# A change to a kernel

A Trainium2 kernel in raw Bass. Each change is traced through the code before it is run; then its result is given, and at the end why.

## The inputs

The reference program's inputs, by name, type and shape:

~~~text
x: float32 [2, 64, 1024]
ctx_4096: float32 [2, 1024, 1024]
L0_xattn_x1_scale: float32 [1]
L0_xattn_x1_zp: float32 [1]
L0_xattn_x2_scale: float32 [1]
L0_xattn_x2_zp: float32 [1]
L0_attn_wq: float32 [1024, 1024]
L0_attn_bq: float32 [1024]
L0_attn_wk: float32 [1024, 256]
L0_attn_bk: float32 [256]
L0_attn_wv: float32 [1024, 256]
L0_attn_bv: float32 [256]
L0_ffn_A: float32 [64, 16, 1024]
L0_ffn_B: float32 [64, 1024, 16]
L0_ffn_Wr: float32 [64, 1024]
L1_xattn_affine_w: float32 [16]
L1_xattn_affine_b: float32 [1]
L1_attn_Wq: float32 [1024, 1024]
L1_attn_Wk: float32 [1024, 256]
L1_attn_Wv: float32 [1024, 256]
L1_attn_Wo: float32 [1024, 1024]
L1_ffn_route_w: float32 [8, 1024]
L1_ffn_A: float32 [8, 16, 1024]
L1_ffn_Bw: float32 [8, 1024, 16]
~~~

## The kernel

This version passes the check below. Parts that the changes do not touch are left out, as marked.

~~~python
from contextlib import ExitStack
import numpy as np
import concourse.bass as bass
from concourse import mybir
F32 = mybir.dt.float32
BF16 = mybir.dt.bfloat16
U32 = mybir.dt.uint32
ALU = mybir.AluOpType
ACT = mybir.ActivationFunctionType
AX = mybir.AxisListType
P = 128
NB = 2
S = 64
D = 1024
KT = D // P
HALF = 512
H, KV, DH = 32, 8, 32
DKV = KV * DH
NPTS = 1024
NN = 16
TILES = NB * NPTS // P
PTP = 64
KROWS = 24
LO, HI = 128, 8
EXPERTS, RANK = 64, 16
EXP1 = 8
SCALING0 = 2.0
QMAX = 255.0
QMID = 128.0
MAGIC = 12582912.0
EPS = 1e-5
ATTN_SCALE = float(1.0 / np.sqrt(np.float32(DH)))
LOWEST = -3.0e38
U8 = mybir.dt.uint8
PAIRS = TILES // 2
GROUPS = ((0, 8), (8, 12), (12, 14), (14, 16))
LOW_BANK = (7, 7, 4, 5)
MASKED = -1.0e30
NORM_OF = (0, 1, 2, 4, 5)
C_ID, C_COS, C_SIN, C_MASK, C_IOTA, C_PCOL, C_SELJ, C_SELK = 0, 128, 160, 192, 256, 264, 265, 273
C_ALL = 289
def shape_constants():
# ... lines 43 to 48 left out
    c[:, C_COS:C_COS + DH] = np.tile(np.cos(ang), (1, 2))
# ... lines 50 to 59 left out
def build(nc, A, out):
    with ExitStack() as ctx:
        sems = {}
        def sem(name):
            if name not in sems:
                sems[name] = ctx.enter_context(nc.semaphore(name))
            return sems[name]
        def sb(name, shape, dt=F32):
            return ctx.enter_context(nc.sbuf_tensor(name, shape, dt))
        ring = sb("ring", [P, 4 * 2048])
        arc = sb("arc", [P, 8192])
        ard = sb("ard", [P, 8192])
        are = sb("are", [P, 12288])
        x = sb("x", [P, D])
        xn = sb("xn", [P, D])
        xnT = sb("xnT", [P, D])
        bufX = sb("bufX", [P, 2048])
        bufY = sb("bufY", [P, 2048])
        bufZ = sb("bufZ", [P, 1280])
        vsb = sb("vsb", [P, NB, DKV])
        hi_mask = sb("hi_mask", [P, TILES * NN, HI], U8)
        knn_d = sb("knn_d", [P, NPTS])
        knn_rows = sb("knn_rows", [P, 2 * NPTS])
        wrT = sb("wrT", [P, KT, EXPERTS])
        cst = sb("cst", [P, C_ALL])
        scal = sb("scal", [P, 24])
        sc2 = sb("sc2", [P, 16])
        stats = sb("stats", [P, 4, 6])
        mv = sb("mv", [P, 2])
        rstd = sb("rstd", [P, 3])
        smx = sb("smx", [P, H])
        sden = sb("sden", [P, H])
        v8 = sb("v8", [P, 4, 8])
        idx = sb("idx", [P, TILES, NN], U32)
        lo_part = sb("lo_part", [P, TILES * NN], U32)
        lof = sb("lof", [P, TILES * NN])
        hi_part = sb("hi_part", [P, TILES * NN], U32)
        loT = sb("loT", [P, len(GROUPS), P], BF16)
        rt = sb("rt", [P, 6 * EXPERTS])
        tbl = bufZ[:, 0:192].rearrange("p (t c) -> p t c", t=3)
        tpart = sb("tpart", [P, 3, 64], BF16)
# ... lines 101 to 106 left out
        cosb = cst[:, C_COS:C_COS + DH]
        sinb = cst[:, C_SIN:C_SIN + DH]
        maskb = cst[:, C_MASK:C_MASK + S]
        iota8 = cst[:, C_IOTA:C_IOTA + HI]
        pcol = cst[:, C_PCOL:C_PCOL + 1]
        s1, z1, s2, z2 = (scal[:, i:i + 1] for i in range(4))
        r1, r2, d1, d2, ss = (sc2[:, i:i + 1] for i in range(5))
        pair = [ctx.enter_context(nc.psum_tensor(n, [P, NPTS], F32)) for n in ("dist_ps", "pair1", "pair2", "pair3")]
        dist_ps = pair[0]
        bank = [pair[i // 2][:, (i % 2) * HALF:(i % 2 + 1) * HALF] for i in range(8)]
        c2 = arc[:, :].bitcast(BF16).rearrange("p (b k n) -> p b k n", b=NB, k=KT)
        BT = arc[:, :].rearrange("p (c n) -> p c n", c=KT)
        Wo = arc[:, :].rearrange("p (k n) -> p k n", k=KT)
        AT = ard[:, :].rearrange("p (k n) -> p k n", k=KT)
# ... lines 121 to 123 left out
        LOb = [are[:, 0:8192].bitcast(BF16), ring[:, :].bitcast(BF16)]
# ... lines 125 to 134 left out
        PT = bufX[:, :].rearrange("p (r c m) -> p r c m", r=4, c=4)
# ... lines 136 to 146 left out
        def layer_weights(l):
            if l == 0:
                return (lambda k, h: W0[:, k, h * HALF:(h + 1) * HALF], lambda k: W0[:, k, D:D + DKV],
                        lambda k: W0[:, k, D + DKV:D + 2 * DKV])
            return (lambda k, h: Wq1[:, k, h * HALF:(h + 1) * HALF], lambda k: Wkv1[:, k, 0:DKV],
                    lambda k: Wkv1[:, k, DKV:2 * DKV])
        ctx_v = A["ctx_4096"].rearrange("b (k p) n -> b p k n", p=P)
        out_v = out.rearrange("b s d -> (b s) d")
        xy_scratch = nc.dram_tensor("xy_scratch", (5, 2 * NB, NPTS), BF16, kind="Internal").ap()
        sq_scratch = nc.dram_tensor("sq_scratch", (3, NB, NPTS), BF16, kind="Internal").ap()
        lo_scratch = nc.dram_tensor("lo_scratch", (NB, P, P), BF16, kind="Internal").ap()
        block = ctx.enter_context(nc.Block())
        @block.sync
        def _(sp):
            def load(dst, src, name):
                sp.dma_start(dst, src).then_inc(sem(name), 16)
# ... lines 163 to 165 left out
            def load_ctx(i):
                if i >= 4:
                    sp.wait_ge(sem("c2_ready"), i - 3)
                b, kp = i // 4, i % 4
                load(slot[i % 4].rearrange("p (k n) -> p k n", k=2), ctx_v[b, :, 2 * kp:2 * kp + 2, :], f"ld_ctx{i}")
# ... lines 171 to 174 left out
            sp.dma_start(sq_scratch.rearrange("t r (p i) -> p (t r) i", p=PTP),
                         sqp.rearrange("p t (b i) -> p (t b) i", b=NB)).then_inc(sem("parts_out"), 16)
            load_ctx(1)
            sp.wait_ge(sem("knn_rows_set"), 2)
            sp.wait_ge(sem("parts_out"), 32)
            xy = xy_scratch.rearrange("t (c b) n -> (t c) b n", c=2)
            for r in range(3):
# ... lines 182 to 190 left out
            for i in range(4):
                sp.wait_ge(sem("c2_ready"), 5 + i)
                load(slot[i].rearrange("p (c n) -> p c n", c=2),
                     A["L0_ffn_A"].rearrange("(c k) r d -> (k r) c d", c=KT)[:, 2 * i:2 * i + 2, :], f"ld_a{i}")
            for i in range(4):
                sp.wait_ge(sem("prep_filled"), 4 * i + 4)
                load(slot[i].rearrange("p (k n) -> p k n", k=16),
                     A["L0_ffn_B"].rearrange("k (p i) r -> p k (i r)", i=8)[:, 16 * i:16 * i + 16, :], f"ld_b{i}")
            sp.wait_ge(sem("qkv_done"), 1)
            load(a1raw, A["L1_ffn_A"].rearrange("e r d -> (e r) d"), "ld_f1")
            load(b1raw.rearrange("p k i r -> p k (i r)"), A["L1_ffn_Bw"].rearrange("k (p i) r -> p k (i r)", i=8), "ld_f1")
            load(rwraw, A["L1_ffn_route_w"], "ld_f1")
            def low_rows(i):
                t0, t1 = GROUPS[i]
                b, r = t0 // 8, slice((t0 % 8) * NN, (t0 % 8) * NN + (t1 - t0) * NN)
                sp.wait_ge(sem("loT_ready"), i + 1)
                sp.dma_start(lo_scratch[b, r, :], loT[0:(t1 - t0) * NN, i, :]).then_inc(sem("flat_done"), 16)
                sp.wait_ge(sem("flat_done"), 16 * (i + 1))
                sp.wait_ge(sem("prep_filled"), 24 + 8 * b)
                for q in range(t0 // 2, t1 // 2):
                    c = q % 4
                    load(LOb[b][:, 4096 * c:4096 * c + 4096],
                         lo_scratch[b, 32 * c:32 * c + 32, :].rearrange("p n -> (p n)").partition_broadcast(P), f"row_done{q}")
            low_rows(0)
            sp.wait_ge(sem("h0_filled"), 2)
            load(Wq1, A["L1_attn_Wq"].rearrange("(k p) n -> p k n", p=P), "ld_wq")
            for i in range(1, len(GROUPS)):
                low_rows(i)
            sp.wait_ge(sem("f1_filled"), 5)
            load(Wkv1[:, :, 0:DKV], A["L1_attn_Wk"].rearrange("(k p) n -> p k n", p=P), "ld_wk")
            load(Wkv1[:, :, DKV:2 * DKV], A["L1_attn_Wv"].rearrange("(k p) n -> p k n", p=P), "ld_wv")
            sp.wait_ge(sem("ffn0_filled"), 2)
            load(Wo, A["L1_attn_Wo"].rearrange("(k p) n -> p k n", p=P), "ld_wo")
            for h in range(2):
                sp.wait_ge(sem("out_ready"), h + 1)
                sp.dma_start(out_v[:, h * HALF:(h + 1) * HALF], xout[:, h * HALF:(h + 1) * HALF]).then_inc(sem("stored"), 16)
            sp.wait_ge(sem("stored"), 32)
        @block.tensor
        def _(pe):
            mm, tp = nc.tensor.matmul, nc.tensor.transpose
            def dist(t):
                b, u, n4 = t // 8, (t // 4) % 2, t % 4
                if t == 0:
                    pe.wait_ge(sem("ld_knn"), 8 * 16)
                if t:
                    pe.wait_ge(sem("dist_free"), t)
                q = knn_L[:, b, :].rearrange("r (u i n) -> r u n i", u=2, n=4)[:, u, n4, :]
                for h in range(2):
                    m = mm(bank[h][:, :], q, knn_R[:, b, h * HALF:(h + 1) * HALF], start=True, stop=True)
                m.then_inc(sem("dist_ready"), 1)
            def transpose_x(n):
                for h in range(2):
                    pe.wait_ge(sem("xn_ready"), 2 * NORM_OF[n] + h + 1)
                    for k in range(4 * h, 4 * h + 4):
                        m = tp(bank[2 + h][:, (k % 4) * P:(k % 4 + 1) * P], xn[:, k * P:(k + 1) * P], ident)
                    m.then_inc(sem("xnT_filled"), 1)
# ... lines 247 to 261 left out
            def preps(first, n, banks, at=()):
                for i in range(n):
                    if i in at:
                        dist(at[i])
                    if i >= len(banks):
                        pe.wait_ge(sem("prep_evac"), first + i - len(banks) + 1)
                    prep(first + i, banks[i % len(banks)])
            def transpose_q(l):
                pe.wait_ge(sem("rope_done"), 3 * l + 2)
                for h in range(2):
                    for c in range(4):
                        m = tp(bank[2 + h][:, c * P:(c + 1) * P], bufX[:, (4 * h + c) * P:(4 * h + c + 1) * P], ident)
                    m.then_inc(sem("qT_filled"), 1)
            def transpose_k(l):
                pe.wait_ge(sem("rope_done"), 3 * l + 3)
                for a in range(2):
                    m = tp(bank[6][:, a * P:(a + 1) * P], bufX[:, D + a * P:D + (a + 1) * P], ident)
                m.then_inc(sem("kT_filled"), 1)
            def qkv(l, at):
                wq, wk, wv = layer_weights(l)
                groups = [(bank[4], lambda k: wq(k, 0), 0, HALF, "q_filled", "ld_wq"),
                          (bank[5], lambda k: wq(k, 1), HALF, HALF, "q_filled", "ld_wq"),
                          (bank[6][:, 0:DKV], wk, D, DKV, "k_filled", "ld_wk"),
                          (bank[7][:, 0:DKV], wv, D + DKV, DKV, "qkv_done", "ld_wv")]
                for g, (o, w, k0, n, filled, loaded) in enumerate(groups):
                    if l == 0:
                        mm(o, onesr[:, :], bias[:, k0:k0 + n], start=True, stop=False)
                    pe.wait_ge(sem(loaded), 16 * (l + 1))
                    for k in range(KT):
                        if (g, k) in at:
                            dist(at[g, k])
                        if l and (g, k) == (3, 0):
                            transpose_q(l)
                        if l and (g, k) == (3, 5):
                            transpose_k(l)
                        m = mm(o, xnTk[:, k, :], w(k), start=(l == 1 and k == 0), stop=(k == KT - 1))
                    m.then_inc(sem(filled), 1)
            def transpose_low(i):
                t0, t1 = GROUPS[i]
                pe.wait_ge(sem("lo_ready"), i + 1)
                tp(bank[LOW_BANK[i]][0:(t1 - t0) * NN, 0:P], lof[:, t0 * NN:t1 * NN], ident).then_inc(sem("loT_filled"), 1)
            def transpose_heads(n):
                pe.wait_ge(sem("heads_ready"), n + 1)
                for i in range(4):
                    c = 4 * (i // 2) + 2 * n + i % 2
                    m = tp(bank[6 + n][:, i * P:(i + 1) * P], xn[:, c * P:(c + 1) * P], ident)
                m.then_inc(sem("oT_filled"), 1)
            def attention(l, at, prep_a, prep_b):
                qkv(l, at)
                if prep_a:
                    pe.wait_ge(sem("ld_wr"), 16)
                    for k in range(KT):
                        m = tp(bank[4][:, k * EXPERTS:(k + 1) * EXPERTS], wrraw[:, k * P:(k + 1) * P],
                               ident[0:EXPERTS, 0:EXPERTS])
                    m.then_inc(sem("wrT_filled"), 1)
                    preps(*prep_a, {2: 7})
                    pe.wait_ge(sem("prep_evac"), prep_a[0] + prep_a[1])
                if l == 0:
                    transpose_q(l)
                    transpose_k(l)
                pe.wait_ge(sem("qkT_ready"), 3 * (l + 1))
                def scores(r):
                    for a in range(2):
                        for j in range(4):
                            for b in range(NB):
                                m = mm(bank[2 + r][S * b:S * b + S, (4 * a + j) * S:(4 * a + j + 1) * S],
                                       qT[32 * r:32 * r + 32, 4 * a + j, S * b:S * b + S],
                                       kTt[32 * r:32 * r + 32, a, S * b:S * b + S], start=True, stop=True)
                    m.then_inc(sem("scores_filled"), 1)
                def probs_transposed(r):
                    pe.wait_ge(sem("probs_ready"), 4 * l + r + 1)
                    for c in range(4):
                        m = tp(bank[2 + r][:, c * P:(c + 1) * P], bufY[:, r * HALF + c * P:r * HALF + (c + 1) * P], ident)
                    m.then_inc(sem("PT_filled"), 1)
                if l == 0:
                    dist(8)
                for r in range(3):
                    scores(r)
                if l == 0:
                    scores(3)
                    pe.wait_ge(sem("v_ready"), 4)
                    preps(*prep_b, {4: 9})
                    probs_transposed(0)
                    pe.wait_ge(sem("prep_evac"), prep_b[0] + prep_b[1])
                else:
                    probs_transposed(0)
                    scores(3)
                pe.wait_ge(sem("v_ready"), 4 * (l + 1))
                for r in range(4):
                    if r < 3:
                        probs_transposed(r + 1)
                    pe.wait_ge(sem("PT_ready"), 4 * l + r + 1)
                    for c in range(4):
                        g = 4 * (c // 2) + r
                        o = (2 * g + c % 2) * DH
                        for dup in range(2):
                            for b in range(NB):
                                m = mm(bank[(2 if r // 2 else 6) + dup][S * b:S * b + S, o:o + DH],
                                       PT[S * dup:S * dup + S, r, c, S * b:S * b + S],
                                       vsb[S * dup:S * dup + S, b, g * DH:(g + 1) * DH], start=True, stop=True)
                    if r % 2:
                        m.then_inc(sem("attn_filled"), 1)
                    if l and r == 2:
                        transpose_heads(0)
                    if l == 0 and r == 0:
                        dist(10)
            pe.wait_ge(sem("ld_cst"), 16)
            dist(0)
            transpose_x(0)
# ... lines 371 to 449 left out
                pe.wait_ge(sem("onehot_ready"), p + 1)
                if p >= 4:
                    pe.wait_ge(sem("picked"), p - 3)
# ... lines 453 to 459 left out
            R = bufY[:, 0:D].rearrange("p (u m j) -> p u j m", u=2, j=4)
            for u in range(2):
                pe.wait_ge(sem("picked"), PAIRS if u else PAIRS - 2)
# ... lines 463 to 483 left out
            pe.wait_ge(sem("wh_ready"), 1)
            tp(bank[7][:, 0:P], xn[:, 0:P], ident).then_inc(sem("whT_filled"), 1)
            pe.wait_ge(sem("whT_ready"), 1)
            for h in range(2):
                mm(bank[4 + h][:, :], xnTk[:, 0, :], BT1.rearrange("p (i q) -> p i q", i=8)[:, :, 64 * h:64 * h + 64],
                   start=True, stop=True).then_inc(sem("ffn1_filled"), 1)
        @block.scalar
        def _(act):
            cp = nc.scalar.copy
            def scale_ctx(i):
                act.wait_ge(sem(f"ld_ctx{i}"), 16)
                nc.scalar.activation(slot[i % 4], slot[i % 4], ACT.Relu, bias=z2, scale=r2)\
                    .then_inc(sem("ctx_scaled"), 1)
            def permute(u):
                if u < 8:
                    if u % 2 == 0:
                        act.wait_ge(sem(f"ld_b{u // 2}"), 16)
                    src = slot[u // 2][:, 1024 * (u % 2):1024 * (u % 2) + 1024].rearrange("p (k i r) -> p i k r", k=8, i=8)
                else:
                    src = b1raw.rearrange("p k i r -> p i k r")
                cp(permuted[u].rearrange("p (i k r) -> p i k r", i=8, k=8), src).then_inc(sem("perm_ready"), 1)
            def evac_preps(first, n, banks):
                for i in range(n):
                    g, bk = first + i, banks[i % len(banks)]
                    act.wait_ge(sem("prep_filled"), g + 1)
                    s, j = (g // 4) % 4, g % 4
                    if g < 16:
                        dst = AT[:, 2 * j:2 * j + 2, 256 * s:256 * s + 256]
                        src = bank[bk][:, :].rearrange("p (k n) -> p k n", k=2)
                    else:
                        dst = BT[:, 2 * s + j // 2, (j % 2) * HALF:(j % 2 + 1) * HALF]
                        src = bank[bk][:, :]
                    cp(dst, src).then_inc(sem("prep_evac"), 1)
            def attention(l, prep_a, prep_b):
                if prep_a:
                    act.wait_ge(sem("wrT_filled"), 1)
                    cp(wrT[:, :, :].rearrange("p k e -> p (k e)"), bank[4][:, :]).then_inc(sem("wrT_ready"), 1)
                    evac_preps(*prep_a)
                def evac_v():
                    act.wait_ge(sem("qkv_done"), l + 1)
                    for b in range(NB):
                        for dup in range(2):
                            cp(vsb[S * dup:S * dup + S, b, :], bank[7][S * b:S * b + S, 0:DKV]).then_inc(sem("v_ready"), 1)
                if l == 0:
                    evac_v()
                for h in range(2):
                    act.wait_ge(sem("qT_filled"), 2 * l + h + 1)
                    cp(bufZ[:, h * HALF:(h + 1) * HALF], bank[2 + h][:, :]).then_inc(sem("qkT_ready"), 1)
                act.wait_ge(sem("kT_filled"), l + 1)
                cp(bufZ[:, D:D + 2 * P], bank[6][:, 0:2 * P]).then_inc(sem("qkT_ready"), 1)
                if l:
                    evac_v()
                def exponentials(r):
                    act.wait_ge(sem("scores_shifted"), 4 * l + r + 1)
                    p = bufY[:, r * HALF:(r + 1) * HALF]
                    nc.scalar.activation(p, p, ACT.Exp, scale=ATTN_SCALE).then_inc(sem("probs_ready"), 1)
                def evac_probs(r):
                    act.wait_ge(sem("PT_filled"), 4 * l + r + 1)
                    cp(bufX[:, r * HALF:(r + 1) * HALF], bank[2 + r][:, :]).then_inc(sem("PT_ready"), 1)
                exponentials(0)
                exponentials(1)
                if l == 0:
                    exponentials(2)
                    evac_preps(*prep_b)
                    exponentials(3)
                    for r in range(4):
                        evac_probs(r)
                else:
                    for r in range(2):
                        evac_probs(r)
                        exponentials(2 + r)
                    evac_probs(2)
                    evac_probs(3)
            def load(dst, src, name):
                act.dma_start(dst, src).then_inc(sem(name), 16)
            load(x[:, :], A["x"].rearrange("b s d -> (b s) d"), "ld_x")
            for i, n in enumerate(("L0_xattn_x1_scale", "L0_xattn_x1_zp", "L0_xattn_x2_scale", "L0_xattn_x2_zp")):
# ... lines 561 to 564 left out
            for n, (o, w) in (("L0_attn_bq", (0, D)), ("L0_attn_bk", (D, DKV)), ("L0_attn_bv", (D + DKV, DKV))):
                load(bufY[0:1, o:o + w], A[n].unsqueeze(0), "ld_bias")
            act.wait_ge(sem("scal_ready"), 5)
            scale_ctx(0)
            scale_ctx(1)
            act.wait_ge(sem("c1T_ones"), 1)
            for h in range(2):
                act.wait_ge(sem("xnT_filled"), h + 1)
                for b in range(NB):
                    src = bank[2 + h][:, :].rearrange("p (k m) -> p k m", k=4)[:, :, S * b:S * b + S]
                    cp(c1T[:, 4 * h:4 * h + 4, b, S * b:S * b + S], src).then_inc(sem("xnT_ready"), 1)
            for i in range(2, 8):
                scale_ctx(i)
            for b in range(NB):
                act.wait_ge(sem("xattn0_filled"), b + 1)
                o, s = S * b, S * (1 - b)
                for h in range(2):
                    nc.scalar.activation(bufX[o:o + S, h * HALF:(h + 1) * HALF], bank[4 + 2 * b + h][s:s + S, :],
                                         ACT.Copy, scale=sc2[s:s + S, 2:3]).then_inc(sem("colsum_ready"), 1)
            act.wait_ge(sem("xattn0_filled"), 2)
            def evac_stage(n):
                for h in range(2):
                    act.wait_ge(sem("xnT_filled"), 2 * n + h + 1)
                    cp(xnT[:, h * HALF:(h + 1) * HALF], bank[2 + h][:, :]).then_inc(sem("xnT_ready"), 1)
            evac_stage(1)
            attention(0, (0, 8, (2, 3)), (8, 8, (6, 7)))
            for u in range(4):
                permute(u)
            evac_preps(16, 8, (4, 5))
            evac_stage(2)
            def evac_low(i):
                n = (GROUPS[i][1] - GROUPS[i][0]) * NN
                act.wait_ge(sem("loT_filled"), i + 1)
                cp(loT[0:n, i, :], bank[LOW_BANK[i]][0:n, 0:P]).then_inc(sem("loT_ready"), 1)
            evac_low(0)
            act.wait_ge(sem("route_top"), 1)
            nc.scalar.activation(rt[:, 256:320], rt[:, 0:64], ACT.Exp, bias=rstd[:, 2:3]).then_inc(sem("route_exp"), 1)
            for u in range(4, 8):
# ... lines 603 to 605 left out
            for h in range(2):
                act.wait_ge(sem("hgT_filled"), h + 1)
                cp(xnT[:, h * HALF:(h + 1) * HALF], bank[2 + h][:, :]).then_inc(sem("hgT_ready"), 1)
            act.wait_ge(sem("ld_f1"), 48)
            permute(8)
            evac_low(2)
            evac_low(3)
            act.wait_ge(sem("dist_ready"), TILES)
            for h in range(2):
                act.wait_ge(sem("f1_filled"), h + 1)
                cp(w1T[:, 4 * h:4 * h + 4, EXP1:EXP1 + P], bank[2 + h][:, :].rearrange("p (k n) -> p k n", k=4))\
                    .then_inc(sem("f1_evac"), 1)
            act.wait_ge(sem("tile_done"), TILES)
            for h in range(2):
                act.wait_ge(sem("f1_filled"), h + 3)
                cp(BT1[:, h * HALF:(h + 1) * HALF], bank[4 + h][:, :]).then_inc(sem("f1_evac"), 1)
            act.wait_ge(sem("f1_filled"), 5)
            cp(w1T[:, :, 0:EXP1], bank[7][:, 0:KT * EXP1].rearrange("p (k n) -> p k n", k=KT)).then_inc(sem("f1_evac"), 1)
            evac_stage(3)
            attention(1, None, None)
            for h in range(2):
                act.wait_ge(sem("oT_filled"), h + 1)
                cp(xnT[:, :].rearrange("p (a n m) -> p n a m", a=2, n=2)[:, h],
                   bank[6 + h][:, :].rearrange("p (a m) -> p a m", a=2)).then_inc(sem("oT_ready"), 1)
            evac_stage(4)
            act.wait_ge(sem("whT_filled"), 1)
            cp(xnTk[:, 0, :], bank[7][:, 0:P]).then_inc(sem("whT_ready"), 1)
        @block.vector
        def _(dve):
            v = nc.vector
            chain = [0]
            def link(ins):
                chain[0] += 1
                ins.then_inc(sem("dve_chain"), 1)
                dve.wait_ge(sem("dve_chain"), chain[0])
            def statistics(h, view=None):
                return v.bn_stats(stats[:, h, :], x[:, h * HALF:(h + 1) * HALF] if view is None else view)
            def normalise(n, meanwhile=None, parts=2):
                v.bn_aggr(mv[:, :], stats[:, 0:parts, :]).then_inc(sem("stats_ready"), 1)
                if meanwhile:
                    meanwhile()
                dve.wait_ge(sem("rstd_ready"), n + 1)
                for h in range(2):
                    c = slice(h * HALF, (h + 1) * HALF)
                    ins = v.tensor_scalar(xn[:, c], x[:, c], mv[:, 0:1], rstd[:, 0:1], ALU.subtract, ALU.mult)
                    if n:
                        ins.then_inc(sem("xn_ready"), 1)
                return ins
            def first_max(t):
                dve.wait_ge(sem("dist_ready"), t + 1)
                v.max(v8[:, 0, :], dist_ps[:, :]).then_inc(sem("max_done"), 1)
            def first_index(t):
                dve.wait_ge(sem("max_done"), 2 * t + 1)
                v.max_index(idx[:, t, 0:8], v8[:, 0, :], dist_ps[:, :])
            def take_out(t):
                if t:
                    dve.wait_ge(sem("tile_done"), t)
                v.match_replace(knn_d[:, :], v8[:, 0, :], dist_ps[:, :], LOWEST).then_inc(sem("dist_free"), 1)
            def second_max(t):
                dve.wait_ge(sem("dist_free"), t + 1)
                v.max(v8[:, 1, :], knn_d[:, :]).then_inc(sem("max_done"), 1)
            def second_index(t):
                dve.wait_ge(sem("max_done"), 2 * t + 2)
                v.max_index(idx[:, t, 8:16], v8[:, 1, :], knn_d[:, :]).then_inc(sem("tile_done"), 1)
            def advance(t):
                second_max(t)
                first_max(t + 1)
                second_index(t)
                first_index(t + 1)
                take_out(t + 1)
            def index_parts(i):
                t0, t1 = GROUPS[i]
                c = slice(t0 * NN, t1 * NN)
                ib = idx[:, t0:t1, :].rearrange("p t k -> p (t k)")
                dve.wait_ge(sem("tile_done"), t1)
                v.tensor_scalar(lo_part[:, c], ib, LO - 1, None, ALU.bitwise_and)
                link(v.tensor_scalar(hi_part[:, c], ib, 7, None, ALU.logical_shift_right))
                v.tensor_copy(lof[:, c], lo_part[:, c]).then_inc(sem("lo_ready"), 1)
                n = (t1 - t0) * NN
                v.tensor_tensor(hi_mask[:, c, :], hi_part[:, c].unsqueeze(2).to_broadcast([P, n, HI]),
                                iota8.unsqueeze(1).to_broadcast([P, n, HI]), ALU.is_equal).then_inc(sem("hi_mask_set"), 1)
            def onehot(q):
                b, c = q // 4, q % 4
                dve.wait_ge(sem(f"row_done{q}"), 16)
                a = LOb[b][:, 4096 * c:4096 * c + 4096]
                v.tensor_scalar(a, a, pcol, None, ALU.is_equal).then_inc(sem("onehot_ready"), 1)
            def round_ctx(i):
                dve.wait_ge(sem("ctx_scaled"), i + 1)
                v.tensor_scalar(slot[i % 4], slot[i % 4], QMAX, MAGIC, ALU.min, ALU.add).then_inc(sem("ctx_rounded"), 1)
            def rope(src, lo, g):
                hd, nr = DH // 2, src.shape[1] // (g * DH)
                ps = src.rearrange("p (r j d) -> p r j d", j=g, d=DH)
                flat, prod = bufX[:, lo:lo + nr * g * DH], bufZ[:, lo:lo + nr * g * DH]
                dst = flat.rearrange("p (j r d) -> p r j d", j=g, d=DH)
                a = prod.rearrange("p (j r d) -> p r j d", j=g, d=DH)
                def table(t, w):
                    return t.unsqueeze(1).unsqueeze(1).to_broadcast([P, nr, g, w])
                v.tensor_tensor(a, ps, table(cosb, DH), ALU.mult)
                v.tensor_tensor(dst[:, :, :, 0:hd], ps[:, :, :, hd:DH], table(sinb[:, 0:hd], hd), ALU.mult)
                link(v.tensor_tensor(dst[:, :, :, hd:DH], ps[:, :, :, 0:hd], table(sinb[:, hd:DH], hd), ALU.mult))
                v.tensor_tensor(flat, flat, prod, ALU.add).then_inc(sem("rope_done"), 1)
            def attention(l, mid, late):
                for h in range(2):
                    dve.wait_ge(sem("q_filled"), 2 * l + h + 1)
                    rope(bank[4 + h], h * HALF, 4)
                    for t in mid[h]:
                        advance(t)
                dve.wait_ge(sem("k_filled"), l + 1)
                rope(bank[6][:, 0:DKV], D, 1)
                for t in mid[2]:
                    advance(t)
                sdv = sden[:, :].rearrange("p (a r j) -> p r a j", a=2, r=4)
                for r in range(4):
                    dve.wait_ge(sem("scores_filled"), 4 * l + r + 1)
                    ps = bank[2 + r][:, :].rearrange("p (c m) -> p c m", c=8)
                    pd = bufY[:, r * HALF:(r + 1) * HALF].rearrange("p (c m) -> p c m", c=8)
                    mx = rt[:, 8 * r:8 * r + 8]
                    if l:
                        link(v.tensor_tensor(pd, ps, maskb.unsqueeze(1).to_broadcast([P, 8, S]), ALU.add))
                        ps = pd
                    link(v.tensor_reduce(mx, ps, AX.X, ALU.max))
# ... lines 727 to 732 left out
                            first_max(8)
                        elif r == 2:
                            second_index(7)
                        else:
                            first_index(8)
                            take_out(8)
                if late:
                    index_parts(0)
                    advance(late[0])
                for r in range(4):
                    dve.wait_ge(sem("probs_ready"), 4 * l + r + 1)
                    ins = v.tensor_reduce(sdv[:, r], bufY[:, r * HALF:(r + 1) * HALF].rearrange("p (a j m) -> p a j m", a=2, j=4),
                                          AX.X, ALU.add)
                link(ins)
                link(v.reciprocal(smx[:, :], sden[:, :]))
                for t in late[1:]:
                    advance(t)
                for n in range(2):
                    dve.wait_ge(sem("attn_filled"), 2 * l + n + 1)
                    rd = smx[:, :].rearrange("p (a n g u) -> p n a g u", a=2, n=2, g=4)[:, n]
                    ov = xn[:, :].rearrange("p (a n g u d) -> p n a g u d", a=2, n=2, g=4, u=2)[:, n]
                    for u in range(2):
                        b = bank[(2 if n else 6) + u].rearrange("p (a n g d) -> p n a g d", a=2, n=2, g=4)[:, n]
                        for a in range(2):
                            ins = v.tensor_tensor(ov[:, a, :, u, :], b[:, a], rd[:, a, :, u].unsqueeze(2).to_broadcast([P, 4, DH]),
                                                  ALU.mult)
                    if l:
                        ins.then_inc(sem("heads_ready"), 1)
                    else:
                        link(ins)
                        xs, xh = (t[:, :].rearrange("p (a n m) -> p n a m", a=2, n=2)[:, n] for t in (x, xn))
                        link(v.tensor_tensor(xs, xs, xh, ALU.add))
                        for a in range(2):
                            ins = v.bn_stats(stats[:, 2 * n + a, :], xs[:, a])
                if l == 0:
# ... lines 768 to 779 left out
            def quantiser():
                dve.wait_ge(sem("ld_scal"), 64)
                v.reciprocal(sc2[:, 0:1], s1).then_inc(sem("scal_ready"), 1)
                v.reciprocal(sc2[:, 1:2], s2).then_inc(sem("scal_ready"), 1)
                v.tensor_scalar(sc2[:, 2:3], z1, -1.0, QMID, ALU.mult, ALU.add).then_inc(sem("scal_ready"), 1)
                v.tensor_scalar(sc2[:, 3:4], z2, -1.0, QMID, ALU.mult, ALU.add).then_inc(sem("scal_ready"), 1)
                v.tensor_tensor(sc2[:, 4:5], s1, s2, ALU.mult).then_inc(sem("scal_ready"), 1)
                dve.wait_ge(sem("scal_ready"), 5)
            dve.wait_ge(sem("ld_x"), 16)
# ... lines 789 to 792 left out
            link(v.tensor_scalar(xn[:, :], xn[:, :], 0.0, QMAX, ALU.max, ALU.min))
            v.tensor_scalar(xn[:, :], xn[:, :], MAGIC, MAGIC + QMID, ALU.add, ALU.subtract).then_inc(sem("xn_ready"), 2)
            dve.wait_ge(sem("xn_ready"), 2)
            def sums():
                link(v.tensor_reduce(sc2[:, 5:6], xn[:, :], AX.X, ALU.add))
                link(v.scalar_tensor_tensor(out=sc2[:, 6:7], in0=d1, scalar=float(D), in1=sc2[:, 5:6], op0=ALU.mult, op1=ALU.add))
                link(v.tensor_tensor(sc2[:, 7:8], sc2[:, 6:7], d2, ALU.mult))
# ... lines 800 to 845 left out
            link(v.match_replace(s1_, v8[:, 2, :], s, LOWEST))
            v.tensor_scalar(rstd[:, 2:3], v8[:, 2, 0:1], -1.0, None, ALU.mult).then_inc(sem("route_top"), 1)
            link(v.max(v8[:, 3, :], s1_))
            link(v.match_replace(s2_, v8[:, 3, :], s1_, LOWEST))
# ... lines 850 to 863 left out
                    .then_inc(sem("hg_ready"), 1)
                if h == 0:
                    index_parts(1)
                advance(12 + h)
            index_parts(2)
            advance(14)
            second_max(TILES - 1)
            second_index(TILES - 1)
            index_parts(3)
            onehot(0)
            for h in range(2):
                dve.wait_ge(sem("ffn0_filled"), h + 1)
                xv = x[:, :].rearrange("p (q i) -> p i q", i=8)[:, 4 * h:4 * h + 4, :]
                ins = v.scalar_tensor_tensor(out=xv, in0=bank[6 + h][:, :].rearrange("p (i q) -> p i q", i=4),
                                             scalar=sc2[:, 11:12], in1=xv, op0=ALU.mult, op1=ALU.add)
                link(ins)
                ins = statistics(h, xv)
            link(ins)
            normalise(3)
            onehot(1)
            onehot(2)
            onehot(3)
            dve.wait_ge(sem("table_filled"), 1)
            link(v.tensor_copy(tbl[:, 0, :].rearrange("p (b h j) -> p h b j", b=NB, h=HI),
                               bank[6][:, 0:64].rearrange("p (h b j) -> p h b j", h=HI, b=NB)))
            link(v.tensor_copy(tpart[:, 0, :], tbl[:, 0, :]))
            link(v.tensor_tensor(tbl[:, 1, :], tbl[:, 0, :], tpart[:, 0, :], ALU.subtract))
            link(v.tensor_copy(tpart[:, 1, :], tbl[:, 1, :]))
            link(v.tensor_tensor(tbl[:, 2, :], tbl[:, 1, :], tpart[:, 1, :], ALU.subtract))
            v.tensor_copy(tpart[:, 2, :], tbl[:, 2, :]).then_inc(sem("table_ready"), 1)
            R = bufY[:, 0:D].rearrange("p (u b n k j) -> p u b n k j", u=2, b=NB, n=4, k=NN)
            def pick(p):
                b, u, n4 = p // 4, (p // 2) % 2, 2 * (p % 2)
                to = R[:, u, b, n4:n4 + 2, :, :].rearrange("p n k j -> p (n k) j")
                got = pair[p % 4][:, :].rearrange("p (m h j) -> p m h j", h=HI, j=4)
                at = hi_mask[:, 2 * NN * p:2 * NN * (p + 1), :]
                dve.wait_ge(sem("gather_filled"), p + 1)
                for h in range(HI):
                    ins = v.copy_predicated(to, at[:, :, h:h + 1].to_broadcast([P, 2 * NN, 4]), got[:, :, h, :])
                    if h < HI - 1:
                        link(ins)
                ins.then_inc(sem("picked"), 1)
            dve.wait_ge(sem("hi_mask_set"), len(GROUPS))
            for p in range(PAIRS):
                pick(p)
                if p < 4:
                    onehot(4 + p)
            for h in range(2):
                dve.wait_ge(sem("mixed_filled"), h + 1)
                xs = x[:, h * HALF:(h + 1) * HALF]
                ins = v.scalar_tensor_tensor(out=xs, in0=bank[h][:, :], scalar=scal[:, 20:21], in1=xs, op0=ALU.add, op1=ALU.add)
                link(ins)
                ins = statistics(h)
            link(ins)
            normalise(4)
            attention(1, [[], [], []], [])
# ... lines 920 to 934 left out
            v.tensor_tensor(xn[:, 0:P].rearrange("p (e r) -> p e r", r=RANK),
                            bank[6][:, EXP1:EXP1 + P].rearrange("p (e r) -> p e r", r=RANK),
                            rt[:, 16:24].unsqueeze(2).to_broadcast([P, EXP1, RANK]), ALU.mult).then_inc(sem("wh_ready"), 1)
            for h in range(2):
                dve.wait_ge(sem("ffn1_filled"), h + 1)
                xv, xo = (t[:, h * HALF:(h + 1) * HALF].rearrange("p (q i) -> p i q", i=8) for t in (x, xout))
                v.tensor_tensor(xo, bank[4 + h][:, :].rearrange("p (i q) -> p i q", i=8), xv, ALU.add)\
                    .then_inc(sem("out_ready"), 1)
        @block.gpsimd
        def _(pool):
            g = nc.gpsimd
            g.memset(knn_L[:, :, :], 1.0).then_inc(sem("knn_rows_set"), 1)
            g.memset(knn_R[:, :, :], 1.0).then_inc(sem("knn_rows_set"), 1)
            g.memset(onesr[:, :], 1.0).then_inc(sem("ones_set"), 1)
            g.memset(rstd[:, 1:2], -0.5).then_inc(sem("ones_set"), 1)
            g.memset(c1T[:, :, :, :].rearrange("p k b m -> p (k b m)"), 1.0).then_inc(sem("c1T_ones"), 1)
            def power(n):
                pool.wait_ge(sem("stats_ready"), n + 1)
                g.tensor_scalar(veps[:, :], mv[:, 1:2], EPS, None, ALU.add).then_inc(sem("veps_ready"), 1)
                pool.wait_ge(sem("veps_ready"), n + 1)
                g.tensor_tensor(rstd[:, 0:1], veps[:, :], rstd[:, 1:2], ALU.pow).then_inc(sem("rstd_ready"), 1)
            power(0)
            for i in range(8):
                pool.wait_ge(sem("ctx_rounded"), i + 1)
                b, kp = i // 4, i % 4
                g.tensor_scalar(c2[:, b, 2 * kp:2 * kp + 2, :].rearrange("p k n -> p (k n)"), slot[i % 4], 1.0,
                                -(MAGIC + QMID), ALU.mult, ALU.add).then_inc(sem("c2_ready"), 1)
            for n in range(1, 6):
                power(n)
_INS = ["x", "ctx_4096", "L0_xattn_x1_scale", "L0_xattn_x1_zp", "L0_xattn_x2_scale", "L0_xattn_x2_zp",
        "L0_attn_wq", "L0_attn_bq", "L0_attn_wk", "L0_attn_bk", "L0_attn_wv", "L0_attn_bv",
        "L0_ffn_A", "L0_ffn_B", "L0_ffn_Wr", "L1_xattn_affine_w", "L1_xattn_affine_b",
        "L1_attn_Wq", "L1_attn_Wk", "L1_attn_Wv", "L1_attn_Wo", "L1_ffn_route_w", "L1_ffn_A", "L1_ffn_Bw"]
def kernel(**inputs):
    import concourse.bacc as bacc
    from concourse.bass_utils import run_bass_kernel_spmd
    nc = bacc.Bacc("TRN2", target_bir_lowering=False, num_devices=1)
    arrays, args = {}, {}
    for name in _INS + ["consts"]:
        a = shape_constants() if name == "consts" else np.ascontiguousarray(inputs[name])
        arrays[f"in_{name}"] = a
        args[name] = nc.dram_tensor(f"in_{name}", a.shape, mybir.dt.from_np(a.dtype), kind="ExternalInput").ap()
    out = nc.dram_tensor("out", (NB, S, D), F32, kind="ExternalOutput").ap()
# ... lines 978 to 981 left out
~~~

## The check

Each version is built for the chip and then run in the instruction-level simulator with its race detector on. The run must end, and the outputs must be finite and agree with the reference within bounds. A version can fail by a data race, a semaphore race, a deadlock, NaN or inf, wrong values, a read of memory that it has not written, or a refusal by the build. The simulator fills memory that was never written with NaN and refuses most reads of bytes that still belong to an earlier tile.

## Change 1, to the kernel above

~~~diff
--- before.py
+++ after.py
@@ -16,6 +16,8 @@
 HALF = 512
 H, KV, DH = 32, 8, 32
 DKV = KV * DH
+VW = DH + 1
+OW = DH + 2
 NPTS = 1024
 NN = 16
 TILES = NB * NPTS // P
@@ -76,7 +78,7 @@
         bufX = sb("bufX", [P, 2048])
         bufY = sb("bufY", [P, 2048])
         bufZ = sb("bufZ", [P, 1280])
-        vsb = sb("vsb", [P, NB, DKV])
+        vsb = sb("vsb", [P, NB, KV, VW])
         hi_mask = sb("hi_mask", [P, TILES * NN, HI], U8)
         knn_d = sb("knn_d", [P, NPTS])
         knn_rows = sb("knn_rows", [P, 2 * NPTS])
@@ -87,8 +89,7 @@
         stats = sb("stats", [P, 4, 6])
         mv = sb("mv", [P, 2])
         rstd = sb("rstd", [P, 3])
-        smx = sb("smx", [P, H])
-        sden = sb("sden", [P, H])
+        rden = sb("rden", [P, 4, 8])
         v8 = sb("v8", [P, 4, 8])
         idx = sb("idx", [P, TILES, NN], U32)
         lo_part = sb("lo_part", [P, TILES * NN], U32)
@@ -220,6 +221,7 @@
             load(Wkv1[:, :, 0:DKV], A["L1_attn_Wk"].rearrange("(k p) n -> p k n", p=P), "ld_wk")
             load(Wkv1[:, :, DKV:2 * DKV], A["L1_attn_Wv"].rearrange("(k p) n -> p k n", p=P), "ld_wv")
             sp.wait_ge(sem("ffn0_filled"), 2)
+            sp.wait_ge(sem("picked"), PAIRS - 2)
             load(Wo, A["L1_attn_Wo"].rearrange("(k p) n -> p k n", p=P), "ld_wo")
             for h in range(2):
                 sp.wait_ge(sem("out_ready"), h + 1)
@@ -310,6 +312,7 @@
                 qkv(l, at)
                 if prep_a:
                     pe.wait_ge(sem("ld_wr"), 16)
+                    pe.wait_ge(sem("qk_copied"), 1)
                     for k in range(KT):
                         m = tp(bank[4][:, k * EXPERTS:(k + 1) * EXPERTS], wrraw[:, k * P:(k + 1) * P],
                                ident[0:EXPERTS, 0:EXPERTS])
@@ -353,12 +356,12 @@
                     pe.wait_ge(sem("PT_ready"), 4 * l + r + 1)
                     for c in range(4):
                         g = 4 * (c // 2) + r
-                        o = (2 * g + c % 2) * DH
+                        o = (4 * (c // 2) + 2 * (r % 2) + c % 2) * OW
                         for dup in range(2):
                             for b in range(NB):
-                                m = mm(bank[(2 if r // 2 else 6) + dup][S * b:S * b + S, o:o + DH],
+                                m = mm(bank[(2 if r // 2 else 6) + dup][S * b:S * b + S, o:o + VW],
                                        PT[S * dup:S * dup + S, r, c, S * b:S * b + S],
-                                       vsb[S * dup:S * dup + S, b, g * DH:(g + 1) * DH], start=True, stop=True)
+                                       vsb[S * dup:S * dup + S, b, g, :], start=True, stop=True)
                     if r % 2:
                         m.then_inc(sem("attn_filled"), 1)
                     if l and r == 2:
@@ -523,8 +526,10 @@
                     act.wait_ge(sem("qkv_done"), l + 1)
                     for b in range(NB):
                         for dup in range(2):
-                            cp(vsb[S * dup:S * dup + S, b, :], bank[7][S * b:S * b + S, 0:DKV]).then_inc(sem("v_ready"), 1)
+                            cp(vsb[S * dup:S * dup + S, b, :, 0:DH],
+                               bank[7][S * b:S * b + S, 0:DKV].rearrange("p (g d) -> p g d", g=KV)).then_inc(sem("v_ready"), 1)
                 if l == 0:
+                    act.wait_ge(sem("v_ones"), 1)
                     evac_v()
                 for h in range(2):
                     act.wait_ge(sem("qT_filled"), 2 * l + h + 1)
@@ -587,6 +592,11 @@
                     act.wait_ge(sem("xnT_filled"), 2 * n + h + 1)
                     cp(xnT[:, h * HALF:(h + 1) * HALF], bank[2 + h][:, :]).then_inc(sem("xnT_ready"), 1)
             evac_stage(1)
+            for i, (o, n) in enumerate(((0, HALF), (HALF, HALF), (0, DKV))):
+                act.wait_ge(sem("k_filled") if i == 2 else sem("q_filled"), 1 if i == 2 else i + 1)
+                if i == 2:
+                    act.wait_ge(sem("rope_done"), 1)
+                cp(xn[:, o:o + n], bank[4 + i][:, 0:n]).then_inc(sem("qk_copied"), 1)
             attention(0, (0, 8, (2, 3)), (8, 8, (6, 7)))
             for u in range(4):
                 permute(u)
@@ -684,11 +694,6 @@
                 n = (t1 - t0) * NN
                 v.tensor_tensor(hi_mask[:, c, :], hi_part[:, c].unsqueeze(2).to_broadcast([P, n, HI]),
                                 iota8.unsqueeze(1).to_broadcast([P, n, HI]), ALU.is_equal).then_inc(sem("hi_mask_set"), 1)
-            def onehot(q):
-                b, c = q // 4, q % 4
-                dve.wait_ge(sem(f"row_done{q}"), 16)
-                a = LOb[b][:, 4096 * c:4096 * c + 4096]
-                v.tensor_scalar(a, a, pcol, None, ALU.is_equal).then_inc(sem("onehot_ready"), 1)
             def round_ctx(i):
                 dve.wait_ge(sem("ctx_scaled"), i + 1)
                 v.tensor_scalar(slot[i % 4], slot[i % 4], QMAX, MAGIC, ALU.min, ALU.add).then_inc(sem("ctx_rounded"), 1)
@@ -706,15 +711,16 @@
                 v.tensor_tensor(flat, flat, prod, ALU.add).then_inc(sem("rope_done"), 1)
             def attention(l, mid, late):
                 for h in range(2):
-                    dve.wait_ge(sem("q_filled"), 2 * l + h + 1)
-                    rope(bank[4 + h], h * HALF, 4)
+                    if l:
+                        dve.wait_ge(sem("q_filled"), 2 * l + h + 1)
+                        rope(bank[4 + h], h * HALF, 4)
                     for t in mid[h]:
                         advance(t)
-                dve.wait_ge(sem("k_filled"), l + 1)
-                rope(bank[6][:, 0:DKV], D, 1)
+                if l:
+                    dve.wait_ge(sem("k_filled"), l + 1)
+                    rope(bank[6][:, 0:DKV], D, 1)
                 for t in mid[2]:
                     advance(t)
-                sdv = sden[:, :].rearrange("p (a r j) -> p r a j", a=2, r=4)
                 for r in range(4):
                     dve.wait_ge(sem("scores_filled"), 4 * l + r + 1)
                     ps = bank[2 + r][:, :].rearrange("p (c m) -> p c m", c=8)
@@ -739,23 +745,19 @@
                 if late:
                     index_parts(0)
                     advance(late[0])
-                for r in range(4):
-                    dve.wait_ge(sem("probs_ready"), 4 * l + r + 1)
-                    ins = v.tensor_reduce(sdv[:, r], bufY[:, r * HALF:(r + 1) * HALF].rearrange("p (a j m) -> p a j m", a=2, j=4),
-                                          AX.X, ALU.add)
-                link(ins)
-                link(v.reciprocal(smx[:, :], sden[:, :]))
                 for t in late[1:]:
                     advance(t)
                 for n in range(2):
                     dve.wait_ge(sem("attn_filled"), 2 * l + n + 1)
-                    rd = smx[:, :].rearrange("p (a n g u) -> p n a g u", a=2, n=2, g=4)[:, n]
-                    ov = xn[:, :].rearrange("p (a n g u d) -> p n a g u d", a=2, n=2, g=4, u=2)[:, n]
+                    ov = xn[:, :].rearrange("p (a n g u d) -> p n u a g d", a=2, n=2, g=4, u=2)[:, n]
+                    got = [bank[(2 if n else 6) + u][:, 0:8 * OW].rearrange("p (s d) -> p s d", d=OW) for u in range(2)]
                     for u in range(2):
-                        b = bank[(2 if n else 6) + u].rearrange("p (a n g d) -> p n a g d", a=2, n=2, g=4)[:, n]
-                        for a in range(2):
-                            ins = v.tensor_tensor(ov[:, a, :, u, :], b[:, a], rd[:, a, :, u].unsqueeze(2).to_broadcast([P, 4, DH]),
-                                                  ALU.mult)
+                        ins = v.reciprocal(rden[:, 2 * n + u, :], got[u][:, :, DH])
+                    link(ins)
+                    for u in range(2):
+                        ins = v.tensor_tensor(ov[:, u], got[u][:, :, 0:DH].rearrange("p (a g) d -> p a g d", a=2),
+                                              rden[:, 2 * n + u, :].rearrange("p (a g) -> p a g", a=2).unsqueeze(3)
+                                              .to_broadcast([P, 2, 4, DH]), ALU.mult)
                     if l:
                         ins.then_inc(sem("heads_ready"), 1)
                     else:
@@ -870,7 +872,6 @@
             second_max(TILES - 1)
             second_index(TILES - 1)
             index_parts(3)
-            onehot(0)
             for h in range(2):
                 dve.wait_ge(sem("ffn0_filled"), h + 1)
                 xv = x[:, :].rearrange("p (q i) -> p i q", i=8)[:, 4 * h:4 * h + 4, :]
@@ -880,9 +881,6 @@
                 ins = statistics(h, xv)
             link(ins)
             normalise(3)
-            onehot(1)
-            onehot(2)
-            onehot(3)
             dve.wait_ge(sem("table_filled"), 1)
             link(v.tensor_copy(tbl[:, 0, :].rearrange("p (b h j) -> p h b j", b=NB, h=HI),
                                bank[6][:, 0:64].rearrange("p (h b j) -> p h b j", h=HI, b=NB)))
@@ -906,8 +904,6 @@
             dve.wait_ge(sem("hi_mask_set"), len(GROUPS))
             for p in range(PAIRS):
                 pick(p)
-                if p < 4:
-                    onehot(4 + p)
             for h in range(2):
                 dve.wait_ge(sem("mixed_filled"), h + 1)
                 xs = x[:, h * HALF:(h + 1) * HALF]
@@ -945,6 +941,7 @@
             g = nc.gpsimd
             g.memset(knn_L[:, :, :], 1.0).then_inc(sem("knn_rows_set"), 1)
             g.memset(knn_R[:, :, :], 1.0).then_inc(sem("knn_rows_set"), 1)
+            g.memset(vsb[:, :, :, :].rearrange("p b g d -> p (b g d)"), 1.0).then_inc(sem("v_ones"), 1)
             g.memset(onesr[:, :], 1.0).then_inc(sem("ones_set"), 1)
             g.memset(rstd[:, 1:2], -0.5).then_inc(sem("ones_set"), 1)
             g.memset(c1T[:, :, :, :].rearrange("p k b m -> p (k b m)"), 1.0).then_inc(sem("c1T_ones"), 1)
@@ -953,14 +950,44 @@
                 g.tensor_scalar(veps[:, :], mv[:, 1:2], EPS, None, ALU.add).then_inc(sem("veps_ready"), 1)
                 pool.wait_ge(sem("veps_ready"), n + 1)
                 g.tensor_tensor(rstd[:, 0:1], veps[:, :], rstd[:, 1:2], ALU.pow).then_inc(sem("rstd_ready"), 1)
+            def onehot(q):
+                b, c = q // 4, q % 4
+                pool.wait_ge(sem(f"row_done{q}"), 16)
+                a = LOb[b][:, 4096 * c:4096 * c + 4096]
+                g.tensor_scalar(a, a, pcol, None, ALU.is_equal).then_inc(sem("onehot_ready"), 1)
             power(0)
             for i in range(8):
                 pool.wait_ge(sem("ctx_rounded"), i + 1)
                 b, kp = i // 4, i % 4
                 g.tensor_scalar(c2[:, b, 2 * kp:2 * kp + 2, :].rearrange("p k n -> p (k n)"), slot[i % 4], 1.0,
                                 -(MAGIC + QMID), ALU.mult, ALU.add).then_inc(sem("c2_ready"), 1)
-            for n in range(1, 6):
-                power(n)
+            power(1)
+            parts = [0]
+            def rope(src, lo, g):
+                hd, nr = DH // 2, src.shape[1] // (g * DH)
+                ps = src.rearrange("p (r j d) -> p r j d", j=g, d=DH)
+                flat, prod = bufX[:, lo:lo + nr * g * DH], bufZ[:, lo:lo + nr * g * DH]
+                dst = flat.rearrange("p (j r d) -> p r j d", j=g, d=DH)
+                a = prod.rearrange("p (j r d) -> p r j d", j=g, d=DH)
+                def table(t, w):
+                    return t.unsqueeze(1).unsqueeze(1).to_broadcast([P, nr, g, w])
+                nc.gpsimd.tensor_tensor(a, ps, table(cosb, DH), ALU.mult).then_inc(sem("rope_part"), 1)
+                nc.gpsimd.tensor_tensor(dst[:, :, :, 0:hd], ps[:, :, :, hd:DH], table(sinb[:, 0:hd], hd), ALU.mult).then_inc(sem("rope_part"), 1)
+                nc.gpsimd.tensor_tensor(dst[:, :, :, hd:DH], ps[:, :, :, 0:hd], table(sinb[:, hd:DH], hd), ALU.mult).then_inc(sem("rope_part"), 1)
+                parts[0] += 3
+                pool.wait_ge(sem("rope_part"), parts[0])
+                nc.gpsimd.tensor_tensor(flat, flat, prod, ALU.add).then_inc(sem("rope_done"), 1)
+            for i, (o, n, j) in enumerate(((0, HALF, 4), (HALF, HALF, 4), (0, DKV, 1))):
+                pool.wait_ge(sem("qk_copied"), i + 1)
+                rope(xn[:, o:o + n], i * HALF, j)
+            power(2)
+            for q in range(6):
+                onehot(q)
+            power(3)
+            onehot(6)
+            onehot(7)
+            power(4)
+            power(5)
 _INS = ["x", "ctx_4096", "L0_xattn_x1_scale", "L0_xattn_x1_zp", "L0_xattn_x2_scale", "L0_xattn_x2_zp",
         "L0_attn_wq", "L0_attn_bq", "L0_attn_wk", "L0_attn_bk", "L0_attn_wv", "L0_attn_bv",
         "L0_ffn_A", "L0_ffn_B", "L0_ffn_Wr", "L1_xattn_affine_w", "L1_xattn_affine_b",
~~~

### Trace

1. The diff, in order.
 - Constants `VW`=33 and `OW`=34.
 - `vsb` becomes [P,2,8,33]. `smx` and `sden` go, `rden` [P,4,8] arrives.
 - SP gains `picked >= PAIRS - 2` before the `Wo` load.
 - PE gains `qk_copied >= 1` before the wrT transposes into bank 4.
 - The attention matmuls write 33 columns at a stride of 34 in banks 6, 7, 2, 3.
 - ACT `evac_v` writes columns 0:32 of each group after `v_ones`, and three new ACT copies move banks 4, 5, 6 into `xn`.
 - DVE loses `onehot`, the layer-0 rope, the denominator sums with their `probs_ready` waits, and gains two reciprocals per n.
 - Pool gains a memset of `vsb`, `onehot` 0..7, and the layer-0 rope with `rope_part`.

2. Space. `vsb` grows by 16 floats (64 bytes), `smx`+`sden` free 256 bytes, `rden` takes 128. The net is 64 bytes less per partition.

3. The ones column. Pool writes all of `vsb` with 1.0 and increments `v_ones`; ACT waits for it before the first `evac_v`, which writes only `0:DH`. PE waits `v_ready` 4 before reading `vsb[..., g, :]`, so column 32 is written and ordered. Layer 1 rewrites columns 0:32 only, so the ones survive. The copy shapes are [64,8,32] on both sides.

4. Matmul columns. For r=0, c=0, o=0; r=1, c=3 gives (4+2+1)*34=238, ending at 271. For r=2, c=1 the slot is 1, in bank 2+dup. All lie below 512 columns. The slot is 4a+g' with a=c//2, g'=2(r%2)+c%2. The old column was (8a+2r+c%2)*32, that is a, n=r//2, g', so the same head. The reader takes `got[u]` as (a g), and `ov[:, u]` is [P,a,g,d] at head 16a+8n+2g'+u, as before. Slots within a pair do not overlap: r=0 uses g' 0,1 and r=1 uses 2,3. Every matmul is a single start=True group, and nothing accumulates, so the `has_written` clearing that the Trainium skill's PSUM page describes harms no sum.

5. Denominator. Column 32 is the sum over 64 keys of `PT[S*dup.., r, c, S*b..]` times 1.0, which is the row sum of the exponentials for that head. `got[u][:, :, DH]` is [P,8] from PSUM, and `rden[:, 2n+u, :]` is [P,8]. The multiply has one PSUM and one SBUF input, so it stays within the one-PSUM-input limit. Is `rden` visible? The second reciprocal carries the link and the DVE waits; the first is earlier in the strict FIFO. The u=0 multiply therefore has an instruction and a completed wait between it and its producer. Column 33 of a slot is never read.

6. Removed `probs_ready` waits on DVE. Who relied on them? The removed reductions did. Later DVE access to `bufY` comes after `attn_filled`, which PE reaches after `probs_transposed(r)` has waited `4*l+r+1`, so transitive order remains. Whether an unseen line uses `smx` or `sden` cannot be settled.

7. The ACT copies into `xn`. Are old readers of `xn` finished? `evac_stage(1)` waits `xnT_filled` 4 first, which follows the last stage-1 transposes. Copy 0 reads bank 4 after `q_filled` 1 and writes `xn[0:512]`; copy 1 reads bank 5 into `xn[512:1024]`; copy 2 reuses `xn[0:256]` after `rope_done` 1. That increment is on Pool's final add, issued after `rope_part` 3, so all three reads of `xn[0:512]` are complete. No overwrite race here.

8. PSUM reuse. Formerly the DVE rope read bank 4 ahead of a `dist_free` that PE waited for; that order has disappeared. The wrT transposes into bank 4 now wait for `qk_copied` 1, which is the copy's own completion. Bank 6 is rewritten by `transpose_k` after `rope_done` 3, which needs `qk_copied` 3. Bank 5 is rewritten by `scores(3)` after `qkT_ready` 3, further down the same chain. Prep banks 2,3 are untouched by the new copies, and bank 7 still waits on `v_ready` 4.

9. Pool rope. Operands are SBUF only, as Pool requires: `xn`, `cst`, `bufX`, `bufZ`. Trip 0: nr=512/128=4, j=4; trip 2: nr=256/32=8, j=1, lo=1024. `rope_part` waits are 3, 6, 9, each equal to every increment issued so far. The Trainium skill's GPSIMD page warns that consecutive Pool instructions are not a barrier between Q7 cores and advises a semaphore wait; the add has one. Constants arrived before PE's `ld_cst` wait, which leads through q_filled and the ACT copy to Pool.

10. `bufX` and `bufZ` neighbours. ACT's `colsum` data in `bufX` is consumed before stage-1 `xn_ready`, as far as the printed flow shows; the consumer line is left out. ACT writes `bufZ[0:1024]` after `qT_filled`, hence `rope_done` 2, while Pool may still write 1024:1280 for k: disjoint. The kT copy follows `rope_done` 3. DVE's later `xn` writes wait for `attn_filled` 1, beyond `rope_done` 3.

11. Can the front part lock? Pool does `power(1)`, then rope; ACT copy 2 needs rope 0, which needs only copy 0; PE needs copy 0, then ACT's `wrT` evacuation, which follows copy 2. DVE's `advance` calls need only dists, and dist(7) comes after the `qk_copied` wait. No cycle. `rope_done` gets 3 from Pool in layer 0, and DVE's first increment in layer 1 lies far behind PE's wait for 3, so the waits 5 and 6 are met only by DVE.

12. Onehots on Pool. `power(2)`, then q=0..5, then `power(3)`. Does `row_done4`/`row_done5` need norm 3? SP's `low_rows(1)` needs `loT_ready` 2, `h0_filled` 2 and `prep_filled` 32. `index_parts(1)` runs on DVE at h == 0 of the hg loop, before `ffn0_filled` and `normalise(3)`; evac_low(1) is among unseen ACT lines before hgT. These are stage-2 events. So Pool reaches `power(3)`. q=6,7 need `index_parts(2)` and (3), issued before `normalise(3)`. `power(4)` follows them, and picks 6,7 need those onehots but not `power(4)`.

13. Operands of `onehot`: bf16 in place, fp32 [P,1] `pcol`, `is_equal`, values below 128 exact. All SBUF. The Trainium skill states no Pool ban on a pointer scalar or a comparison. Each waits its own DMA at 16, the full count. PE waits `onehot_ready` p+1; increments come from Pool alone in q order, and a later one needs every core's share.

14. Removed DVE `row_done` waits guarded only its own in-place write; Pool now has them. The buffer contents were already fixed by the DMA's own waits, so an earlier Pool write meets no new tenant visible here.

15. SP's `picked >= 6`. Gathers and picks need rows, table and onehots, and not `Wo`. The rows for q=7 precede it in SP order. `out_ready` comes later. No cycle.

16. Weighing. No printed line yields a fault. The riskiest access is the third copy into `xn[0:256]`, closed by `act.wait_ge(sem("rope_done"), 1)` behind `pool.wait_ge(sem("rope_part"), parts[0])`. Bank 4 is next, closed by `qk_copied`. The remaining risk is in unseen aliases of `xn` or `bufZ` and the builder's view of Pool comparisons. The forecast is that the version passes.

Verdict before the run: it passes the check (chance of passing: 77 in 100).

### Result

The version passed the check. It also gave the right result on a Trainium2 chip.

## Why change 1 passed

A near version failed with a data race:

~~~text
PsumBankConflict: PSUM bank conflict (core 0): PE WRITE(pair2) and the earlier Activation READ(pair2) both use PSUM bank 4, partitions 0-31, and nothing orders them: the earlier instruction is Activation instruction #30 and engine PE is only synchronized with Activation instructions through #29.
Prior Instruction I-1862 : ACT TensorCopy wait:S[q_filled]>=1 out=[dt.float32@xn_set:[[1024, 128], [1, 512]]] in=[dt.float32@pair2_set:[[1024, 128], [1, 512]]]  update:S[qk_copied]++1
[cut]
~~~

From that version to this one:

~~~diff
--- before.py
+++ after.py
@@ -313,4 +313,5 @@
                 if prep_a:
                     pe.wait_ge(sem("ld_wr"), 16)
+                    pe.wait_ge(sem("qk_copied"), 1)
                     for k in range(KT):
                         m = tp(bank[4][:, k * EXPERTS:(k + 1) * EXPERTS], wrraw[:, k * P:(k + 1) * P],
~~~

The weakest place is PSUM bank 4. Layer 0's q half lands there; ACT's first new copy reads it with `cp(xn[:, o:o + n], bank[4 + i][:, 0:n])`, and PE soon writes the `wrT` transposes into the same bank. Between them PE waits for `ld_wr`, a DMA semaphore that says nothing about ACT's copy. `pe.wait_ge(sem("qk_copied"), 1)` supplies the order: ACT's first copy makes the first increment on its completion, and the transposes follow the wait.

The near version lacks exactly this line. Its message names an Activation TensorCopy with `wait:S[q_filled]>=1`, input `pair2_set`, update `qk_copied`, against a PE write to bank 4. PE knew Activation only through #29, and the copy is #30. The PE instruction's text is cut, so that it is a `wrT` transpose is likely, fixed by the one added line.

In the kernel before the change DVE's `rope(bank[4 + h], h * HALF, 4)` read the bank ahead of its `advance` calls; a `dist` wait of PE on `dist_free` likely ordered it, but the `at` and `mid` arguments are left out.

The rule is the message's: the two accesses need an order. The Trainium skill's PSUM page agrees for the chip: a TensorE write and a ScalarE read at once in one bank and quadrant raise `PSUM_COLLISION`. The near version on a chip: not run.

The trace in hindsight. The forecast was right. Step 8 decided it: it names bank 4, the lost DVE order and `qk_copied` 1, the very wait whose absence fails. Step 16 ranks that access second, after the reuse of `xn[0:256]`, which `rope_done` 1 does close. Step 8's remark on `dist_free`, step 10 on the `colsum` consumer, step 12 on `evac_low(1)`, step 14's "guarded only its own in-place write" and step 15 on what the gathers need rest wholly or partly on left-out lines. The result settles the doubts about unseen uses of `smx` and `sden`, about unseen aliases, and about Pool's comparison with a pointer scalar, which built and gave the right result on the chip.

To carry over. When a PSUM read moves from one engine to another, find the next write to that bank and check that the writing engine waits on a semaphore which the new reader's own instruction increments, or on one further down the same chain, as `rope_done` 3 and `qkT_ready` 3 are in step 8; the old reader's incidental waits no longer cover it.
